# A change to a kernel

A Trainium2 kernel in raw Bass. Each change is traced through the code before it is run; then its result is given, and at the end why.

## The inputs

From the reference program:

~~~python
kernel_name = 'mk_gnn_resnorm_d4_gnn_r32_f0b73e'
~~~

The reference program's inputs, by name, type and shape:

~~~text
x: float32 [3125, 128]
src: int32 [100000]
dst: int32 [100000]
edge_attr_32: float32 [100000, 32]
edge_type_9: int32 [100000]
edge_weight: float32 [100000]
L0_gnn_W1: float32 [128, 128]
L0_gnn_b1: float32 [128]
L0_gnn_W2: float32 [128, 128]
L0_gnn_b2: float32 [128]
L1_gnn_Wq: float32 [128, 128]
L1_gnn_bq: float32 [128]
L1_gnn_Wk: float32 [128, 128]
L1_gnn_bk: float32 [128]
L1_gnn_Wv: float32 [128, 128]
L1_gnn_bv: float32 [128]
L1_gnn_We: float32 [32, 128]
L1_gnn_Wskip: float32 [128, 128]
L1_gnn_bskip: float32 [128]
L1_gnn_W1: float32 [128, 128]
L1_gnn_b1: float32 [128]
L1_gnn_W2: float32 [128, 128]
L1_gnn_b2: float32 [128]
L3_gnn_weights: float32 [3, 18, 128, 128]
L3_gnn_biases: float32 [3, 18, 128]
~~~

## The kernel

This version passes the check below. Parts that the changes do not touch are left out, as marked.

~~~python
from contextlib import ExitStack
import numpy as np
import concourse.bass as bass
from concourse import mybir
ALU = mybir.AluOpType
ACT = mybir.ActivationFunctionType
F32 = mybir.dt.float32
I32 = mybir.dt.int32
U16 = mybir.dt.uint16
BF16 = mybir.dt.bfloat16
AX = mybir.AxisListType
P = 128
D = 128
# ... lines 14 to 20 left out
CHUNK = 5
# ... lines 22 to 24 left out
GROUP = 8
SLOTS = 64
RING = SLOTS // GROUP
EARLY = 2
ROUNDS = -(-PAIRS // (2 * GROUP))
PAIRS_PAD = ROUNDS * 2 * GROUP
# ... lines 31 to 45 left out
REGIONS = 4
# ... lines 47 to 49 left out
W_WAYS = 4
W_GROUPS = -(-(TILES + WINDOWS - 1) // GROUP)
# ... lines 52 to 55 left out
SCAT = 17
# ... lines 57 to 72 left out
    def sb(self, name, shape, dt=F32):
        return self.stack.enter_context(self.nc.sbuf_tensor(name, shape, dt))
    def sem(self, name):
        s = self.nc.alloc_semaphore(name)
        Memory.spent.append(s)
        return s
class Chain:
    def __init__(self, eng, sem, start=0):
        self.eng, self.sem, self.start, self.n = eng, sem, start, 0
# ... lines 82 to 87 left out
def load_and_record(nc, S, dram, w):
    with ExitStack() as stack:
# ... lines 90 to 96 left out
        filled, loaded, placed = m.sem("filled"), m.sem("loaded"), m.sem("placed")
# ... lines 98 to 100 left out
        blank, raw_in, in_place, turned, kept = m.sem("w_blank"), m.sem("raw_in"), S["w_in_place"], m.sem("w_turned"), m.sem("w_kept")
# ... lines 102 to 258 left out
def scatter_records(nc, S, name, target, attr_from=None, attr_to=None):
    with ExitStack() as stack:
        m = Memory(nc, stack)
        place = m.sb(name + "_place", [P, 2 * SCAT], I32)
# ... lines 263 to 332 left out
    def __init__(self, m, S, name, per, pair_blocks, outputs, stored=False):
# ... lines 334 to 337 left out
        self.rows = m.sb(name + "_rows", [P, pair_blocks, P * REC])
        self.fields = self.rows[:, :, :].rearrange("p b (e r) -> p b e r", r=REC)
        self.nodes = m.sb(name + "_nodes", [P, self.cols]) if stored else None
# ... lines 341 to 356 left out
def index_stage(nc, S, dram, tag, node_field, records, specs, send=None):
    with ExitStack() as stack:
# ... lines 359 to 369 left out
        order, built, turned, kept, filed, saved = (m.sem(tag + n) for n in (
# ... lines 371 to 377 left out
        def _(pool):
# ... lines 379 to 392 left out
            for k, s in enumerate(stairs):
                pool.wait_ge(tiled, k + 1)
                pool.nop(nofuse=True)
                for c in range(s.blocks):
                    pool.indirect_dma_start(out=s.rows[:, c, :], out_offset=None, in_=whole,
                                            in_offset=bass.IndirectOffsetOnAxis(ap=s.tile_i[:, c:c + 1], axis=0)).then_inc(got[k], 16)
# ... lines 399 to 524 left out
def sort_by_block(nc, S, dram):
# ... lines 526 to 528 left out
    with ExitStack() as stack:
# ... lines 530 to 541 left out
        before = m.sb("sb_before", [ROWS3, 1])
        base_i = m.sb("sb_basei", [ROWS3, TILES], I32)
        digits = m.sb("sb_digits", [ROWS3, TILES], BF16)
        place = m.sb("sb_place", [P, TILES])
        order, ready, marked, added, asked, told, split, spread, ranked, chose = (m.sem("sb_" + n) for n in (
# ... lines 547 to 634 left out
        pool.indirect_dma_start(out=dram["rec_by_src"], out_offset=bass.IndirectOffsetOnAxis(ap=S["pos"][:, c:c + 1], axis=0),
                                in_=S["rec"][:, c * REC:(c + 1) * REC], in_offset=None).then_inc(S["sent"], 16)
# ... lines 637 to 639 left out
def link_nodes(nc, S, dram):
    WHOLE, REST = divmod(W_GROUPS, W_WAYS)
    MAIN = KEYS // 16 * 16
    with ExitStack() as stack:
# ... lines 644 to 649 left out
        brought, laid = m.sem("ln_brought"), m.sem("ln_laid")
        paired, cleared, blank, marked = (m.sem("ln_" + n) for n in ("paired", "cleared", "blank", "marked"))
        heated = [m.sem(f"ln_heated{q}") for q in range(W_WAYS)]
        evicted, saved = ([m.sem(f"ln_{n}{r}") for r in range(REGIONS)] for n in ("evicted", "saved"))
# ... lines 654 to 656 left out
        def _(pool):
# ... lines 658 to 660 left out
            for c in range(PAIR_BLOCKS):
# ... lines 662 to 665 left out
                pool.indirect_dma_start(out=feats[:, :], out_offset=None, in_=tiles,
                                        in_offset=bass.IndirectOffsetOnAxis(ap=S["dst_tile"][:, c:c + 1], axis=0)).then_inc(brought, 16)
# ... lines 668 to 739 left out
def linked_sum(nc, S, dram, tag, which, weights=None, biases=None):
    WAYS = 4
    with ExitStack() as stack:
        m = Memory(nc, stack)
        links = m.sb(tag + "_links", [P, WAYS, ROWS])
        landed = [m.sem(f"{tag}_landed{q}") for q in range(WAYS)]
# ... lines 746 to 809 left out
def gather_sum(nc, S, dram, tag, name, table, index, second=None):
    width, WAYS = D, 4
    GROUPS = -(-PAIRS // GROUP)
    TILE_GROUPS = -(-TILES // GROUP)
    WHOLE, REST = divmod(GROUPS, RING)
# ... lines 815 to 817 left out
    got, landed = S["got"], S["landed"]
    with ExitStack() as stack:
        m = Memory(nc, stack)
        hot = m.sb(tag + "_hot", [P, WAYS, GROUP, P])
        summed, heated = ([m.sem(f"{tag}_{n}{q}") for q in range(WAYS)] for n in ("summed", "hot"))
        cleared, numbered = m.sem(tag + "_cleared"), m.sem(tag + "_numbered")
        loc, ps = S[name + "_loc"], S["ps"]
        iota = ps[:, 7 * BANK:7 * BANK + P]
        area = ps[:, 7 * BANK + P:7 * BANK + P + PIECE]
        if back:
            y = m.sb(tag + "_y", [P, 2, HW])
            product, biased = m.sem(tag + "_product"), m.sem(tag + "_biased")
            saved = [m.sem(f"{tag}_saved{k}") for k in range(2)]
# ... lines 831 to 836 left out
            fetched, stored, carried, ready, climbing, tiled, got_rows, stepped, flipped, listed, order, packed, built, flat, placed, filed = (
# ... lines 838 to 849 left out
        def size(n):
            return min(GROUP, PAIRS - n * GROUP)
        def keep_rows(eng, k, first, last):
# ... lines 853 to 855 left out
            if last == BLOCKS:
                eng.wait_ge(saved[k], 16 * ((BLOCKS + 1 - k) // 2))
# ... lines 858 to 879 left out
        def _(act):
            if back:
                keep_rows(act, 1, 0, ROWS_BEFORE)
                for n, (array, k, lo, hi) in enumerate(flats):
                    act.wait_ge(flat, n + 1)
                    act.activation(array[:, lo:hi], free[:, 0:hi - lo], ACT.Copy).then_inc(placed, 1)
                keep_rows(act, 1, ROWS_BEFORE, BLOCKS)
                act.wait_ge(placed, len(flats))
        @block.gpsimd
        def _(pool):
# ... lines 890 to 895 left out
            for g in range(0 if back else EARLY, TILE_GROUPS):
                if back and g == ROWS_AT + RING:
                    pool.wait_ge(tiled, 1)
                    pool.nop(nofuse=True)
                    for c in range(s.blocks):
                        pool.indirect_dma_start(out=s.rows[:, c, :], out_offset=None, in_=by_src,
                                                in_offset=bass.IndirectOffsetOnAxis(ap=s.tile_i[:, c:c + 1], axis=0)).then_inc(got_rows, 16)
# ... lines 903 to 906 left out
                for c in range(g * GROUP, min((g + 1) * GROUP, TILES)):
                    slot = (c + shift * GROUP) % SLOTS
                    pool.indirect_dma_start(out=got[:, slot * D:(slot + 1) * D], out_offset=None, in_=table,
                                            in_offset=bass.IndirectOffsetOnAxis(ap=index[:, c:c + 1], axis=0)).then_inc(landed[slot // GROUP], 16)
            if back:
                pool.wait_ge(placed, len(flats))
                for k in range(2):
                    pool.wait_ge(saved[k], 16 * ((BLOCKS + 1 - k) // 2))
                for g in range(EARLY):
# ... lines 916 to 918 left out
                    for c in range(g * GROUP, (g + 1) * GROUP):
                        slot = (c + TILE_GROUPS * GROUP) % SLOTS
                        pool.indirect_dma_start(out=got[:, slot * D:(slot + 1) * D], out_offset=None, in_=second[0],
                                                in_offset=bass.IndirectOffsetOnAxis(ap=second[1][:, c:c + 1], axis=0)).then_inc(landed[slot // GROUP], 16)
        @block.vector
        def _(dve):
# ... lines 925 to 928 left out
            def compare(q, start):
                dve.tensor_tensor(hot[:, q], iota[:, :].unsqueeze(1).to_broadcast([P, GROUP, P]),
                                  loc[:, bass.ds(start, GROUP)].unsqueeze(2).to_broadcast([P, GROUP, P]), ALU.is_equal).then_inc(heated[q], 1)
            def bias(b):
                if b >= 2:
                    dve.wait_ge(saved[b % 2], 16 * (b // 2))
                for k in range(PIECES):
                    dve.wait_ge(product, b * PIECES + k + 1)
# ... lines 937 to 990 left out
            else:
# ... lines 992 to 995 left out
                for k in range(REST):
                    dve.wait_ge(summed[k % WAYS], (WHOLE * RING + k) // WAYS + 1)
                    compare(k % WAYS, start_of(WHOLE, k))
        @block.tensor
        def _(pe):
# ... lines 1001 to 1004 left out
            def landed_group(i, k, lands, pairs=GROUP):
# ... lines 1006 to 1008 left out
                pe.wait_ge(heated[q], i * (RING // WAYS) + (k // WAYS + 1))
                if lands:
                    ring = (k + shift) % RING
                    pe.wait_ge(landed[ring], i * (16 * GROUP) + (earlier[ring] + 16 * lands))
# ... lines 1013 to 1018 left out
            def rows_of(b, n):
                pe.wait_ge(heated[n % WAYS], n // WAYS + 1)
                for k in range(PIECES):
                    if b or k:
                        pe.wait_ge(biased, b * PIECES + k)
                    pe.matmul(area, S["x_t"][:, b * D:(b + 1) * D], S["ms_w"][:, HW + k * PIECE:HW + (k + 1) * PIECE],
                              start=True, stop=True).then_inc(product, 1)
            def flatten(n):
# ... lines 1027 to 1032 left out
                pe.wait_ge(placed, n + 1)
# ... lines 1034 to 1057 left out
    dve.nop(nofuse=True)
# ... lines 1059 to 1070 left out
def mlp_layer(nc, S, dram, tag, first):
    with ExitStack() as stack:
# ... lines 1073 to 1083 left out
        averaged, turned, kept, hidden, active, product, biased, gelued, rooted, order, normed = (
            m.sem(f"{tag}_{n}") for n in ("averaged", "turned", "kept", "hidden", "active", "product", "biased",
# ... lines 1086 to 1096 left out
        def _(dve):
            link = Chain(dve, order)
            def average(c):
# ... lines 1100 to 1102 left out
                if c >= 2:
                    dve.wait_ge(turned, c - 1)
# ... lines 1105 to 1110 left out
            for c in range(CHUNKS):
# ... lines 1112 to 1114 left out
                dve.wait_ge(product, c + 1)
# ... lines 1116 to 1128 left out
        def _(pool):
            sent, last_sent = part_of(tag)
            each = -(-(last_sent - sent) // CHUNKS)
            for c in range(CHUNKS):
                for sem, some in ((turned, each - 2 * (each // 3)), (hidden, each // 3), (product, each // 3)):
# ... lines 1134 to 1138 left out
        def _(pe):
            def turn(c):
# ... lines 1141 to 1144 left out
                last.then_inc(turned, 1)
            turn(0)
            for c in range(CHUNKS):
                pe.wait_ge(kept, c + 1)
# ... lines 1149 to 1159 left out
                last.then_inc(product, 1)
        @block.scalar
        def _(act):
            def keep(c):
                act.wait_ge(turned, c + 1)
                act.activation(agg_t[:, c % 2, :], ps[:, 0:CW], ACT.Copy).then_inc(kept, 1)
# ... lines 1166 to 1177 left out
def mlp_and_linked_sum(nc, S, dram, weights, biases):
    WAYS, WIDE = 4, 4
# ... lines 1180 to 1183 left out
    with ExitStack() as stack:
# ... lines 1185 to 1191 left out
        landed = [m.sem(f"f_landed{q}") for q in range(WAYS)]
        eased = m.sem("f_eased")
        cleared, summed, turned, kept, hidden, active, product, biased, gelued, varied, rooted, order, normed = (
            m.sem("f_" + n) for n in ("cleared", "summed", "turned", "kept", "hidden", "active", "product", "biased",
# ... lines 1196 to 1205 left out
        def rows(name, c):
            return S[name][:, chunks[c][0] * D:chunks[c][1] * D]
        def load(eng, b, lo, hi):
            if b < BLOCKS:
                if b >= WAYS:
                    eng.wait_ge(summed, b - WAYS + 1)
                eng.dma_start(links[b % WAYS][:, lo:hi], table[b * P:(b + 1) * P, lo:hi]).then_inc(landed[b % WAYS], 16)
# ... lines 1213 to 1229 left out
        def _(act):
            def keep(c):
                act.wait_ge(turned, c + 1)
                act.activation(agg_t[:, 0:width(c)], area(c), ACT.Copy).then_inc(kept, 1)
# ... lines 1234 to 1255 left out
        def _(pe):
            def turn(c):
# ... lines 1258 to 1261 left out
                last.then_inc(turned, 1)
            def widen(c):
                pe.wait_ge(kept, c + 1)
                pe.matmul(area(c), w1, agg_t[:, 0:width(c)], start=True, stop=True).then_inc(hidden, 1)
            def narrow(c):
# ... lines 1267 to 1269 left out
                last.then_inc(product, 1)
            def gather(b):
                pe.wait_ge(landed[b % WAYS], 32 * (b // WAYS + 1))
# ... lines 1273 to 1292 left out
        def _(dve):
# ... lines 1294 to 1297 left out
            for c, (lo, hi) in enumerate(chunks):
                n, now = hi - lo, t[:, 0:width(c)]
                dve.wait_ge(product, c + 1)
# ... lines 1301 to 1320 left out
def project(nc, S, dram):
    with ExitStack() as stack:
        m = Memory(nc, stack)
        x_t = m.sb("qkv_xT", [P, 2, CW])
        kv = m.sb("qkv_kv", [P, 2, CHUNK, 2 * D])
        turned, kept, product, split, drained = (m.sem("qkv_" + n) for n in ("turned", "kept", "product", "split", "drained"))
        saved = [m.sem(f"qkv_saved{k}") for k in range(2)]
# ... lines 1328 to 1331 left out
        def _(pool):
            first, last = part_of("project")
            for n in range(last - first):
                pool.wait_ge(product, max(1, n * BLOCKS // (last - first)))
                pool.nop(nofuse=True)
                send_some(pool, S, dram, first + n, first + n + 1)
        @block.scalar
        def _(act):
            for c in range(CHUNKS):
                act.wait_ge(turned, c + 1)
                if c >= 2:
                    act.wait_ge(product, (c - 1) * CHUNK)
                act.activation(x_t[:, c % 2, :], ps[:, 0:CW], ACT.Copy).then_inc(kept, 1)
            act.wait_ge(kept, CHUNKS)
        @block.tensor
        def _(pe):
            def turn(c):
                if c:
                    pe.wait_ge(kept, c)
                for b in range(CHUNK):
                    last = pe.transpose(ps[:, b * D:(b + 1) * D], S["x"][:, (c * CHUNK + b) * D:(c * CHUNK + b + 1) * D], S["ident"][:, :])
                last.then_inc(turned, 1)
            turn(0)
            for c in range(CHUNKS):
                if c + 1 < CHUNKS:
                    turn(c + 1)
                else:
                    pe.wait_ge(kept, c + 1)
                for b in range(CHUNK):
                    if c:
                        pe.wait_ge(drained, (c - 1) * CHUNK + b + 1)
                    pe.matmul(outs[:, b, :], x_t[:, c % 2, b * D:(b + 1) * D], S["w_qkvs"][:, :], start=True, stop=True).then_inc(product, 1)
        @block.vector
        def _(dve):
            for c in range(CHUNKS):
                if c >= 2:
                    dve.wait_ge(saved[c % 2], (c // 2) * 16)
                for b in range(CHUNK):
                    at = (c * CHUNK + b) * D
                    dve.wait_ge(product, c * CHUNK + b + 1)
                    dve.tensor_tensor(S["q"][:, at:at + D], outs[:, b, 0:D], S["b_row"][:, 0:D], ALU.add)
                    dve.tensor_tensor(S["skip"][:, at:at + D], outs[:, b, 3 * D:4 * D], S["b_row"][:, 3 * D:4 * D], ALU.add)
                    last = dve.tensor_tensor(kv[:, c % 2, b, :], outs[:, b, D:3 * D], S["b_row"][:, D:3 * D], ALU.add)
                    last.then_inc(drained, 1)
                dve.wait_ge(drained, (c + 1) * CHUNK)
                dve.engine_nop().then_inc(split, 1)
        @block.sync
        def _(sp):
            for c in range(CHUNKS):
                sp.wait_ge(split, c + 1)
                sp.dma_start(dram["kv"][c * (CHUNK * P):(c + 1) * (CHUNK * P), :].rearrange("(b p) d -> p b d", p=P),
                             kv[:, c % 2]).then_inc(saved[c % 2], 16)
            for k in range(2):
# ... lines 1385 to 1396 stand in the diff
        locr = m.sb("sc_locr", [1, WAYS, STEP * P])
        hot_t = m.sb("sc_hotT", [P, WAYS, STEP * P])
        prod = m.sb("sc_prod", [P, 2, STEP * D])
        landed, featured, placed, turned, kept, heated, product, added, multiplied, scored, saved = (
            [m.sem(f"sc_{n}{h}") for h in range(WAYS)] for n in ("landed", "featured", "placed", "turned",
            "kept", "heated", "product", "added", "multiplied", "scored", "saved"))
        spread = [m.sem(f"sc_spread{h}") for h in range(WAYS)]
        cleared = m.sem("sc_cleared")
        ps = S["ps"]
        block = stack.enter_context(nc.Block(no_gpsimd_drain=True))
        def size(n):
            return min(STEP, PAIRS - n * STEP)
        def times(q):
            return WHOLE + (q < TAIL)
        def qe(q):
            return ps[:, (q % 2) * 2 * BANK:(q % 2) * 2 * BANK + STEP * D]
        def feat(q):
            return ps[:, (q % 2) * 2 * BANK + BANK:(q % 2) * 2 * BANK + BANK + STEP * D]
        def turn(q):
            return ps[:, (4 + q % 2) * BANK:(4 + q % 2) * BANK + P]
        def spread_loc(q):
            return ps[:, (6 + q % 2) * BANK:(6 + q % 2) * BANK + STEP * P]
        def before_last(eng, sems, q, i):
            eng.wait_ge(sems[(q - 2) % WAYS], i + 1 + (q >= 2))
        @block.gpsimd
# ... lines 1422 to 1432 stand in the diff
            rows = P * PAIRS_PAD
# ... lines 1434 to 1442 stand in the diff
                sp.wait_ge(spread[q], i + 1)
                sp.dma_start(locr[0:1, q, :], dram["loc"][n * STEP:(n + 1) * STEP, :].rearrange("(a k) e -> a (k e)", a=1)).then_inc(placed[q], 16)
        @block.scalar
        def _(act):
            def turn_out(n):
                i, q = divmod(n, WAYS)
                act.wait_ge(turned[q], i + 2)
                before_last(act, product, q, i)
                act.activation(attr_t[:, q % 2, :], turn(q), ACT.Copy).then_inc(kept[q], 1)
            def store(n):
                i, q = divmod(n, WAYS)
                act.wait_ge(added[q], i + 2)
                act.dma_start(dram["ve"][n], kve[:, q, 1, :]).then_inc(saved[q], 16)
# ... lines 1456 to 1459 left out
                store(n)
            for q in range(WAYS):
                act.wait_ge(saved[q], 16 * times(q))
        @block.vector
        def _(dve):
            dve.memset(S["alpha"][:, :, :], 0.0).then_inc(cleared, 1)
            dve.wait_ge(cleared, 1)
            for q in range(WAYS):
                for s in (heated, added, scored, kept):
                    dve.sem_inc(s[q], 1)
            def heat(i, q):
# ... lines 1471 to 1482 stand in the diff
                dve.tensor_tensor(prod[:, q % 2, :].rearrange("p (k d) -> p k d", d=D), qe(q).rearrange("p (k d) -> p k d", d=D),
                                  kve[:, q, 0, :].rearrange("p (k d) -> p k d", d=D), ALU.mult).then_inc(multiplied[q], 1)
# ... lines 1485 to 1504 stand in the diff
        def _(pe):
            for q in range(WAYS):
                pe.sem_inc(turned[q], 1)
                pe.sem_inc(product[q], 1)
                pe.sem_inc(spread[q], 1)
            def spread_row(i, q):
                pe.wait_ge(placed[q], (i + 1) * 16)
                before_last(pe, heated, q, i)
                pe.matmul(spread_loc(q), S["ones"][0:1, :], locr[0:1, q, :], start=True, stop=True).then_inc(spread[q], 1)
            def step(i, q):
                start = i * (WAYS * STEP) + q * STEP
                _, cols = nc.values_load_multi_w_load_instructions(
                    S["dst_steps"][0:1, bass.ds(start + PAIR_COLS, STEP)], engines=[mybir.EngineType.PE], min_val=0,
                    max_val=(BLOCKS - 1) * D, skip_runtime_bounds_check_because="block numbers are counts of blocks")
                pe.wait_ge(featured[q], (i + 1) * 16)
                before_last(pe, kept, q, i)
                pe.transpose(turn(q), attr[:, q, :], S["ident"][:, :]).then_inc(turned[q], 1)
                before_last(pe, scored, q, i)
                pe.wait_ge(heated[q], i + 2)
                for j in range(STEP):
                    pe.matmul(qe(q)[:, j * D:(j + 1) * D], hot_t[:, q, j * P:(j + 1) * P],
                              S["q"][:, bass.ds(cols[j], D)], start=True, stop=True)
                pe.wait_ge(kept[q], i + 2)
                pe.matmul(feat(q), attr_t[:, q % 2, :], S["w_e"][:, :], start=True, stop=True).then_inc(product[q], 1)
            for q in range(2):
                spread_row(0, q)
            with pe.Fori(0, WHOLE) as i:
                for q in range(WAYS):
                    step(i, q)
                    if q + 2 < WAYS:
                        spread_row(i, q + 2)
                    else:
                        spread_row(i + 1, q + 2 - WAYS)
            for q in range(TAIL):
                step(WHOLE, q)
                if q + 2 < TAIL:
                    spread_row(WHOLE, q + 2)
def softmax_and_weigh(nc, S, dram):
    L = PAIRS_PAD
    HR = HEADS * PAIR_BLOCKS
# ... lines 1545 to 1556 stand in the diff
        over = m.sb("mx_over", [HEADS, 2, P])
        cross = m.sb("mx_cross", [HEADS, P + 1])
        into = m.sb("mx_into", [P, HEADS])
        turned, kept, stored, loaded, order, asked, told, ready, exped, shared, done = (m.sem("mx_" + n) for n in (
            "turned", "kept", "stored", "loaded", "order", "asked", "told", "ready", "exped", "shared", "done"))
        tallied, logged, weighted = (m.sem("mx_" + n) for n in ("tallied", "logged", "weighted"))
        guard = m.sb("mx_guard", [P, 1])
        divided, refilled = ([m.sem(f"mx_{n}{h}") for h in range(HEADS)] for n in ("divided", "refilled"))
        ps = S["ps"]
        flat_alpha = dram["alpha"].rearrange("h b e -> h (b e)")
        TURN_AT, FIRST = 4, 3
        WAYS, FACED = 6, 3
        OWN = GROUP - FACED
        GROUPS = -(-PAIRS // GROUP)
        WHOLE, REST = divmod(GROUPS, WAYS)
        ve = m.sb("wv_ve", [P, WAYS, GROUP, D])
        hot = m.sb("wv_hot", [P, WAYS, GROUP, P])
        landed, summed, heated, weighed = ([m.sem(f"wv_{n}{q}") for q in range(WAYS)] for n in ("landed", "summed", "hot", "weighed"))
        cleared, numbered, added, apart = (m.sem("wv_" + n) for n in ("cleared", "numbered", "added", "apart"))
# ... lines 1576 to 1583 left out
        def _(pe):
            for q in range(WAYS):
                pe.sem_inc(summed[q], 1)
            for n in range(HR):
                h, c = divmod(n, PAIR_BLOCKS)
                if n >= 4:
                    pe.wait_ge(kept, n - 3)
                pe.transpose(ps[:, (n % 4) * BANK:(n % 4) * BANK + P], S["alpha"][:, h, c * P:(c + 1) * P], S["ident"][:, :]).then_inc(turned, 1)
# ... lines 1592 to 1598 left out
            for n in range(HR):
# ... lines 1600 to 1604 left out
                pe.transpose(turned_back(n), turn[:, n, :], S["ident"][:, :]).then_inc(turned, 1)
            pe.wait_ge(cleared, 2)
            def group(i, q):
                columns = load_columns(nc, S, mybir.EngineType.PE, "dst", 1, start_of(i, q))
                pe.wait_ge(heated[q], i + 1)
                pe.wait_ge(faced[q], i + 1)
                pe.wait_ge(weighed[q], i + 1)
                for j in range(GROUP):
                    last = pe.matmul(ps[:, bass.ds(columns[j], D)], hot[:, q, j, :], ve[:, q, j, :],
                                     start=False, stop=True, skip_group_check=True)
                last.then_inc(summed[q], 1)
            with pe.Fori(0, WHOLE) as i:
# ... lines 1617 to 1630 left out
        def _(act):
            for n in range(HR):
                act.wait_ge(turned, n + 1)
                act.activation(turn[:, n, :], ps[:, (n % 4) * BANK:(n % 4) * BANK + P], ACT.Copy,
                               scale=float(HEAD) ** -0.5).then_inc(kept, 1)
            for h in range(HEADS):
                act.wait_ge(ready, h + 1)
                act.activation(back[:, h, :], score[:, h, :], ACT.Exp).then_inc(exped, 1)
# ... lines 1639 to 1641 left out
            for h in range(HEADS):
                act.wait_ge(weighted, h + 1)
                act.activation(score[:, h, :], score[:, h, :], ACT.Exp).then_inc(shared, 1)
# ... lines 1645 to 1655 left out
            for n in range(HR):
                h, c = divmod(n, PAIR_BLOCKS)
                act.wait_ge(turned, HR + n + 1)
# ... lines 1659 to 1662 left out
            for q in range(WAYS):
                act.wait_ge(faced[q], WHOLE + (q < REST))
        @block.sync
        def _(sp):
            for h in range(HEADS):
                sp.wait_ge(kept, (h + 1) * PAIR_BLOCKS)
# ... lines 1669 to 1671 left out
            for h in range(HEADS):
                sp.dma_start(score[:, h, :], flat_alpha[h, 0:P * L].rearrange("(p c) -> p c", p=P)).then_inc(loaded, 16)
            def bring(n):
                i, q = divmod(n, WAYS)
                sp.wait_ge(summed[q], i + 1)
                sp.dma_start(ve[:, q].rearrange("p (s k) d -> p s (k d)", s=2), dram["ve"][2 * n:2 * n + 2, :, :].rearrange("s e x -> e s x")).then_inc(landed[q], 16)
            for n in range(WAYS):
                bring(n)
            for h in range(HEADS):
                sp.wait_ge(shared, h + 1)
                sp.dma_start(flat_alpha[h, 0:P * L].rearrange("(p c) -> p c", p=P), score[:, h, :]).then_inc(divided[h], 16)
            for h in range(HEADS):
                sp.wait_ge(divided[h], 16)
                sp.dma_start(turn[:, h * PAIR_BLOCKS:(h + 1) * PAIR_BLOCKS, :],
                             dram["alpha"][h].rearrange("(c p) e -> p c e", p=P)).then_inc(refilled[h], 16)
            for n in range(WAYS, GROUPS):
                bring(n)
# ... lines 1689 to 1702 stand in the diff
            def forward(a):
                return a
            def backward(a):
                return a[:, ::-1]
            link(dve.tensor_tensor_scan(open_b[:, :], node_b[:, :], node_b[:, :], 0.0, ALU.add, ALU.min))
            link(dve.tensor_tensor_scan(backward(open_a[:, :]), backward(node_a[:, :]), backward(node_a[:, :]), 0.0, ALU.add, ALU.min))
            link(dve.tensor_tensor_scan(open_s[:, :], same[:, :], same[:, :], 1.0, ALU.mult, ALU.min))
            dve.wait_ge(loaded, 16 * HEADS)
            for h in range(HEADS):
                link(dve.scalar_tensor_tensor(score[:, h, :], bad[:, :], -BIG, score[:, h, :], ALU.mult, ALU.add))
            def carried(way, turn_back, edge, src, out, none, meet, add):
                run = backward if turn_back else forward
                last = 0 if turn_back else L - 1
                for h in range(HEADS):
                    link(dve.tensor_tensor_scan(run(out[:, h, :]), run(edge[:, :]), run(src[:, h, :]), none, meet, add))
# ... lines 1718 to 1730 left out
            def carry(h, kept, of, meet, add):
                link(dve.scalar_tensor_tensor(of[:, h, :], kept[:, :], into[:, h:h + 1], of[:, h, :], meet, add))
            stops = ends[:, HEADS:2 * HEADS]
            link(dve.tensor_scalar_mul(stops, anyc[:, 0:1].to_broadcast([P, HEADS]), -BIG))
            carried(0, False, node_b, score, top, -BIG, ALU.add, ALU.max)
            for h in range(HEADS):
                carry(h, open_b, top, ALU.add, ALU.max)
            link(dve.tensor_scalar_mul(stops, anyc[:, 1:2].to_broadcast([P, HEADS]), -BIG))
            carried(1, True, node_a, top, back, -BIG, ALU.add, ALU.max)
            for h in range(HEADS):
                carry(h, open_a, back, ALU.add, ALU.max)
                link(dve.tensor_tensor(score[:, h, :], score[:, h, :], back[:, h, :], ALU.subtract))
# ... lines 1743 to 1745 left out
            carried(2, False, same, back, top, 0.0, ALU.mult, ALU.add)
            for h in range(HEADS):
                carry(h, open_s, top, ALU.mult, ALU.add)
            link(dve.tensor_scalar_mul(stops, anyc[:, 1:2].to_broadcast([P, HEADS]), -BIG))
            carried(3, True, node_a, top, back, -BIG, ALU.add, ALU.max)
            for h in range(HEADS):
                carry(h, open_a, back, ALU.add, ALU.max)
                dve.engine_nop().then_inc(tallied, 1)
            for h in range(HEADS):
                dve.wait_ge(logged, h + 1)
                dve.tensor_tensor(score[:, h, :], score[:, h, :], back[:, h, :], ALU.subtract).then_inc(weighted, 1)
            dve.wait_ge(weighted, HEADS)
            dve.wait_ge(turned, HR)
            dve.wait_ge(kept, HR)
# ... lines 1760 to 1762 left out
            def mark(i, q):
                dve.wait_ge(summed[q], i + 1)
                dve.tensor_tensor(hot[:, q, 0:OWN, :], iota[:, :].unsqueeze(1).to_broadcast([P, OWN, P]),
                                  S["dst_loc"][:, bass.ds(start_of(i, q), OWN)].unsqueeze(2).to_broadcast([P, OWN, P]), ALU.is_equal).then_inc(heated[q], 1)
            def weigh(i, q):
                cols = bass.ds(start_of(i, q), GROUP)
                dve.wait_ge(landed[q], (i + 1) * 16)
# ... lines 1770 to 1788 left out
            for q in range(WAYS):
                dve.wait_ge(summed[q], WHOLE + (q < REST) + 1)
            dve.tensor_tensor(S["skip"][:, :], S["skip"][:, :], ps[:, 0:BLOCKS * D], ALU.add).then_inc(added, 1)
            dve.wait_ge(added, 1)
def residual_norm(nc, S, dram, tag, light, out=None):
    with ExitStack() as stack:
# ... lines 1795 to 1799 left out
        varied, rooted, order, normed, saved = (m.sem(f"{tag}_{n}") for n in ("varied", "rooted", "order", "normed", "saved"))
# ... lines 1801 to 1829 left out
        if out is not None:
            @block.sync
            def _(sp):
                whole, cut = (BLOCKS - 1) * P, BLOCKS // 2
                for lo, hi in ((0, cut), (cut, BLOCKS - 1)):
                    sp.wait_ge(normed, hi)
                    sp.dma_start(out[lo * P:hi * P, :].rearrange("(b p) d -> p b d", p=P),
                                 S["x"][:, lo * D:hi * D].rearrange("p (b d) -> p b d", d=D)).then_inc(saved, 16)
                sp.wait_ge(normed, BLOCKS)
                sp.dma_start(out[whole:N, :], S["x"][0:N - whole, (BLOCKS - 1) * D:]).then_inc(saved, 16)
                sp.wait_ge(saved, 48)
def norm_and_messages(nc, S, dram):
    AREAS = 4
    LISTED_AT, FLAT_AT = 3, 5
    with ExitStack() as stack:
# ... lines 1845 to 1849 left out
        turned, kept, product, biased = (m.sem("ms_" + n) for n in ("turned", "kept", "product", "biased"))
        saved = [m.sem(f"ms_saved{k}") for k in range(3)]
        carried, packed, built, flat, placed = (m.sem("ms_" + k) for k in ("carried", "packed", "built", "flat", "placed"))
# ... lines 1853 to 1862 left out
        def keep_rows(eng, b):
            eng.wait_ge(biased, (b + 1) * PIECES)
            eng.dma_start(dram["y_forward"][b * P:(b + 1) * P, :], y[:, b % 3, :]).then_inc(saved[b % 3], 16)
        @block.sync
        def _(sp):
# ... lines 1868 to 1871 left out
            for k in range(3):
                sp.wait_ge(saved[k], 16 * ((BLOCKS + 2 - k) // 3))
# ... lines 1874 to 1882 left out
        def _(act):
            def keep(c):
                act.wait_ge(turned, c + 1)
                act.activation(S["x_t"][:, c * CW:(c + 1) * CW], ps[:, 0:CW], ACT.Copy).then_inc(kept, 1)
# ... lines 1887 to 1892 left out
            for b in range(BLOCKS):
# ... lines 1894 to 1897 left out
                if b == FLAT_AT:
                    act.wait_ge(flat, 1)
                    act.activation(S["d_msg"][:, :], flattening, ACT.Copy).then_inc(placed, 1)
                if b % 2:
                    keep_rows(act, b)
            act.wait_ge(placed, 1)
        @block.tensor
        def _(pe):
            def turn(c):
                pe.wait_ge(normed, (c + 1) * CHUNK)
                if c:
                    pe.wait_ge(kept, c)
                for b in range(CHUNK):
                    last = pe.transpose(ps[:, b * D:(b + 1) * D], S["x"][:, c * CW + b * D:c * CW + (b + 1) * D], S["ident"][:, :])
                last.then_inc(turned, 1)
# ... lines 1913 to 1920 left out
            for b in range(BLOCKS):
                if b % CHUNK == 0:
                    pe.wait_ge(kept, b // CHUNK + 1)
                for k in range(PIECES):
# ... lines 1925 to 1927 left out
                    pe.matmul(area(n), S["x_t"][:, b * D:(b + 1) * D], S["ms_w"][:, k * PIECE:(k + 1) * PIECE],
                              start=True, stop=True).then_inc(product, 1)
# ... lines 1930 to 1934 left out
        def _(dve):
# ... lines 1936 to 1969 left out
            for b in range(BLOCKS):
# ... lines 1971 to 1974 left out
                if b >= 3:
                    dve.wait_ge(saved[b % 3], 16 * (b // 3))
                for k in range(PIECES):
                    n = b * PIECES + k
                    dve.wait_ge(product, n + 1)
# ... lines 1980 to 1986 left out
def gnn_kernel(nc, ins, out):
    def scratch(name, shape, dt=F32):
        return nc.dram_tensor(name, shape, dt, kind="Internal").ap()
    dram = {
# ... lines 1991 to 1993 left out
        "linked": scratch("linked", [2, WINDOWS, KEYS, P]), "loc": scratch("loc", [PAIR_COLS, P]),
        "node": scratch("node", [PAIR_COLS * P + P]), "src_firsts": scratch("src_firsts", [TILES]), "kv": scratch("kv", [ROWS, 2 * D]),
        "ve": scratch("ve", [PAIRS_PAD // 4, P, 4 * D]), "alpha": scratch("alpha", [HEADS, PAIR_COLS, P]),
# ... lines 1997 to 1999 left out
    with ExitStack() as stack:
        m = Memory(nc, stack)
        S = {
# ... lines 2003 to 2005 left out
            "dst_loc": m.sb("dst_loc", [P, PAIR_COLS]), "d_src": m.sb("d_src", [P, PAIR_COLS], I32),
# ... lines 2007 to 2013 left out
        with ExitStack() as first:
# ... lines 2015 to 2020 left out
            with nc.If(unsorted > 0):
                for eng in (nc.gpsimd, nc.scalar, nc.tensor, nc.vector, nc.sync):
                    eng.nop(nofuse=True)
# ... lines 2024 to 2026 left out
            with ExitStack() as joined:
# ... lines 2028 to 2031 left out
                S["win_steps"] = j.sb("win_steps", [1, (2 * W_BLOCKS + SPLIT_BLOCKS) * P], I32)
                S["dst_tile"] = j.sb("pair_tiles", [P, PAIR_BLOCKS], I32)
                index_stage(nc, S, dram, "ix", 1, dram["rec_by_dst"],
                            [("win", NODES, W_BLOCKS, [(S["win_lo"], "low"), (S["win_key"], "key"), (S["win_w"], "weight")]),
                             ("dst", P, PAIR_BLOCKS, [(S["dst_loc"], "local"), (S["d_src"], "source")], True)],
                            send="index")
                link_nodes(nc, S, dram)
            linked_sum(nc, S, dram, "l0", 0)
            mlp_layer(nc, S, dram, "m0", True)
        Memory.clear(nc)
        S["skip"] = m.sb("skip", [P, BLOCKS * D])
# ... lines 2043 to 2050 stand in the diff
                project(nc, S, dram)
                scores(nc, S, dram)
            softmax_and_weigh(nc, S, dram)
        Memory.clear(nc)
        tables = [dram[k].rearrange("n (r d) -> (n r) d", d=D) for k in ("y_forward", "y_back")]
        with ExitStack() as last:
            r = Memory(nc, last)
            S["src_loc"] = r.sb("src_loc", [P, PAIR_COLS])
            S["d_msg"], S["s_msg"] = (r.sb(n, [P, TILES], I32) for n in ("d_msg", "s_msg"))
            S["src_steps"] = r.sb("src_steps", [1, 3 * PAIR_COLS], I32)
            S["got"], S["landed"] = r.sb("got", [P, SLOTS * D]), [r.sem(f"landed{q}") for q in range(RING)]
# ... lines 2062 to 2088 left out
~~~

## The check

Each version is built for the chip and then run in the instruction-level simulator with its race detector on. The run must end, and the outputs must be finite and agree with the reference within bounds. A version can fail by a data race, a semaphore race, a deadlock, NaN or inf, wrong values, a read of memory that it has not written, or a refusal by the build. The simulator fills memory that was never written with NaN and refuses most reads of bytes that still belong to an earlier tile.

## Change 1, to the kernel above

~~~diff
--- before.py
+++ after.py
@@ -1385,12 +1385,12 @@
                 sp.wait_ge(saved[k], 16 * ((CHUNKS + 1 - k) // 2))
 def scores(nc, S, dram):
     STEP = P // EDGE_DIM
-    WAYS = 6
+    WAYS, RUNS = 6, 2
     STEPS = -(-PAIRS // STEP)
     WHOLE, TAIL = divmod(STEPS, WAYS)
     with ExitStack() as stack:
         m = Memory(nc, stack)
-        kv = m.sb("sc_kv", [P, WAYS, STEP, 2 * D])
+        kv = m.sb("sc_kv", [P, RUNS * WAYS, STEP, 2 * D])
         kve = m.sb("sc_kve", [P, WAYS, 2, STEP * D])
         attr = m.sb("sc_attr", [P, WAYS, STEP * EDGE_DIM])
         attr_t = m.sb("sc_attrT", [P, 2, P])
@@ -1422,11 +1422,12 @@
         def _(pool):
             for n in range(WHOLE * WAYS + TAIL):
                 i, q = divmod(n, WAYS)
-                pool.wait_ge(added[q], i + 1)
-                pool.nop(nofuse=True)
+                if i >= RUNS:
+                    pool.wait_ge(added[q], i + 2 - RUNS)
+                    pool.nop(nofuse=True)
                 for j in range(size(n)):
                     c = n * STEP + j
-                    pool.indirect_dma_start(out=kv[:, q, j, :], out_offset=None, in_=dram["kv"],
+                    pool.indirect_dma_start(out=kv[:, (i % RUNS) * WAYS + q, j, :], out_offset=None, in_=dram["kv"],
                                             in_offset=bass.IndirectOffsetOnAxis(ap=S["d_src"][:, c:c + 1], axis=0)).then_inc(landed[q], 16)
         @block.sync
         def _(sp):
@@ -1434,9 +1435,10 @@
             for n in range(STEPS):
                 i, q = divmod(n, WAYS)
                 if n == 4 * WAYS:
-                    for name, a in (("before", dram["node"][0:rows]), ("node", dram["node"][1:1 + rows]), ("after", dram["node"][2:2 + rows]),
-                                    ("place", dram["loc"].rearrange("b e -> (b e)")[0:rows])):
-                        sp.dma_start(S["mx_" + name][:, :], a.rearrange("(p c) -> p c", p=P)).then_inc(S["noded"], 16)
+                    here, behind = (dram["node"][k:k + rows].rearrange("(p c) -> p c", p=P) for k in (0, PAIRS_PAD))
+                    sp.dma_start(S["mx_node"][:, 0:PAIRS_PAD], here).then_inc(S["noded"], 16)
+                    sp.dma_start(S["mx_node"][:, PAIRS_PAD:PAIRS_PAD + 2], behind[:, 0:2]).then_inc(S["noded"], 16)
+                    sp.dma_start(S["mx_place"][:, :], dram["loc"].rearrange("b e -> (b e)")[0:rows].rearrange("(p c) -> p c", p=P)).then_inc(S["noded"], 16)
                 sp.wait_ge(turned[q], i + 1)
                 sp.dma_start(attr[:, q, :].rearrange("p (k d) -> p k d", d=EDGE_DIM),
                              dram["attr_pairs"][n * STEP:(n + 1) * STEP, :, :].rearrange("k e d -> e k d")).then_inc(featured[q], 16)
@@ -1471,12 +1473,13 @@
                 dve.wait_ge(spread[q], i + 2)
                 dve.wait_ge(product[q], i + 1)
                 dve.tensor_scalar(hot_t[:, q, :], spread_loc(q), S["part"][:, 0:1], None, ALU.is_equal).then_inc(heated[q], 1)
-            def score(i, q, saves, pairs=STEP):
+            def score(i, q, saves, pairs=STEP, run=0):
+                kv_now = kv[:, run * WAYS + q]
                 dve.wait_ge(landed[q], i * (16 * STEP) + 16 * pairs)
                 dve.wait_ge(product[q], i + 2)
                 if saves is not None:
                     dve.wait_ge(saved[q], saves * 16)
-                dve.tensor_tensor(kve[:, q].rearrange("p a (k d) -> p k a d", d=D), kv[:, q].rearrange("p k (a d) -> p k a d", a=2),
+                dve.tensor_tensor(kve[:, q].rearrange("p a (k d) -> p k a d", d=D), kv_now.rearrange("p k (a d) -> p k a d", a=2),
                                   feat(q).rearrange("p (k d) -> p k d", d=D).unsqueeze(2).to_broadcast([P, STEP, 2, D]),
                                   ALU.add).then_inc(added[q], 1)
                 dve.wait_ge(added[q], i + 2)
@@ -1485,20 +1488,22 @@
                 dve.wait_ge(multiplied[q], i + 1)
                 dve.tensor_reduce(S["alpha"][:, :, bass.ds(i * (WAYS * STEP) + q * STEP, STEP)].rearrange("p a k -> p k a"),
                                   prod[:, q % 2, :].rearrange("p (k a c) -> p k a c", a=HEADS, c=HEAD), AX.X, ALU.add).then_inc(scored[q], 1)
-            def round_of(i, saves):
+            def round_of(i, saves, run):
                 heat(i, 0)
                 heat(i, 1)
                 for q in range(WAYS):
                     if q + 2 < WAYS:
                         heat(i, q + 2)
-                    score(i, q, saves)
-            round_of(0, None)
-            with dve.Fori(1, WHOLE) as i:
-                round_of(i, i)
+                    score(i, q, saves, run=run)
+            assert RUNS == 2 and WHOLE % 2
+            round_of(0, None, 0)
+            with dve.Fori(0, WHOLE // 2) as i:
+                round_of(i * 2 + 1, i * 2 + 1, 1)
+                round_of(i * 2 + 2, i * 2 + 2, 0)
             for q in range(TAIL):
                 heat(WHOLE, q)
             for q in range(TAIL):
-                score(WHOLE, q, WHOLE, size(WHOLE * WAYS + q))
+                score(WHOLE, q, WHOLE, size(WHOLE * WAYS + q), run=WHOLE % 2)
             for q in range(WAYS):
                 dve.wait_ge(scored[q], times(q) + 1)
         @block.tensor
@@ -1545,12 +1550,13 @@
     with ExitStack() as stack:
         m = Memory(nc, stack)
         turn = m.sb("mx_turn", [P, HR, P])
-        node, node_b, node_a, loc = (S["mx_" + name] for name in ("node", "before", "after", "place"))
+        nodes, loc = S["mx_node"], S["mx_place"]
+        node_b, node_a = m.sb("mx_before", [P, L]), m.sb("mx_after", [P, L])
         bad = m.sb("mx_bad", [P, L])
         score = m.sb("mx_score", [P, HEADS, L])
         top = m.sb("mx_top", [P, HEADS, L])
         back = m.sb("mx_back", [P, HEADS, L])
-        open_b, open_a, open_s = node, m.sb("mx_openafter", [P, L]), loc
+        open_b, open_a, open_s = nodes[:, 0:L], m.sb("mx_openafter", [P, L]), loc
         ends = m.sb("mx_ends", [P, 2 * HEADS])
         anyc = m.sb("mx_any", [P, 2])
         same = m.sb("mx_same", [P, L])
@@ -1689,14 +1695,14 @@
         @block.vector
         def _(dve):
             link = Chain(dve, order)
-            dve.wait_ge(S["noded"], 16 * 4)
+            dve.wait_ge(S["noded"], 16 * 3)
             link(dve.memset(guard[:, :], 1e-16))
             link(dve.tensor_scalar(bad[:, :], loc[:, :], 0.0, None, ALU.is_lt))
             link(dve.tensor_scalar(loc[:, :], loc[:, :], float(P), None, ALU.is_ge))
             link(dve.tensor_tensor(bad[:, :], bad[:, :], loc[:, :], ALU.add))
-            link(dve.tensor_tensor(same[:, :], node_b[:, :], node[:, :], ALU.is_equal))
-            link(dve.tensor_tensor(node_b[:, :], node_b[:, :], node[:, :], ALU.not_equal))
-            link(dve.tensor_tensor(node_a[:, :], node_a[:, :], node[:, :], ALU.not_equal))
+            link(dve.tensor_tensor(same[:, :], nodes[:, 0:L], nodes[:, 1:L + 1], ALU.is_equal))
+            link(dve.tensor_tensor(node_b[:, :], nodes[:, 0:L], nodes[:, 1:L + 1], ALU.not_equal))
+            link(dve.tensor_tensor(node_a[:, :], nodes[:, 2:L + 2], nodes[:, 1:L + 1], ALU.not_equal))
             for k, edge in enumerate((node_b, node_a)):
                 link(dve.tensor_reduce(anyc[:, k:k + 1], edge[:, :], AX.X, ALU.max))
                 link(dve.tensor_scalar_mul(edge[:, :], edge[:, :], -BIG))
@@ -2043,8 +2049,8 @@
         with ExitStack() as layer:
             a = Memory(nc, layer)
             S["alpha"] = a.sb("alpha_cols", [P, HEADS, PAIR_COLS])
-            for name in ("before", "node", "after", "place"):
-                S["mx_" + name] = a.sb("mx_" + name, [P, PAIRS_PAD])
+            S["mx_node"] = a.sb("mx_node", [P, PAIRS_PAD + 2])
+            S["mx_place"] = a.sb("mx_place", [P, PAIRS_PAD])
             S["noded"] = a.sem("mx_noded")
             with ExitStack() as early:
                 S["q"] = Memory(nc, early).sb("q", [P, BLOCKS * D])
~~~

### Trace

1. Hunks in order.
 - `scores` header: `RUNS = 2`; `sc_kv` grows from WAYS to 12 slots per partition. The `landed` list stays at one semaphore per `h in range(WAYS)`.
 - Pool loop: no wait for rounds 0 and 1; afterwards `added[q]` at `i + 2 - RUNS`; destination slot `(i % RUNS) * WAYS + q`; still increments `landed[q]`.
 - Sync: three loads into `mx_node` (L+2 columns) and `mx_place`, on `noded`.
 - Vector `score`: reads `kv[:, run * WAYS + q]`; the loop is unrolled by two.
 - `softmax_and_weigh`: `node_b`, `node_a` become local tiles; `open_b` is a view of `mx_node`; the `noded` wait becomes 48; comparisons read shifted views.
 - Layer scope: `mx_before` and `mx_after` removed there; `mx_node` is two columns wider.

2. Slot reuse in `kv`. Vector first raises `added[q]` by one (`for s in (heated, added, scored, kept): dve.sem_inc(s[q], 1)`), and each `score(i, q)` adds one. After score(i-2) the count is 1 + (i-1) = i. Pool's wait for round i is `i + 2 - 2 = i`. Round 2 into run 0 waits for 2, so score(0, q) has read run 0. Round 3 waits for 3, so score(1, q) has read run 1. The tail waits for WHOLE, which is score(WHOLE-2). Does any gather overwrite unread data? Not if `score` itself read its data at the right time; the read of `kv_now` is the instruction that increments `added`.

3. Run parity on Vector. Round 0 uses run 0. The loop handles rounds 2i+1 in run 1 and 2i+2 in run 0. At i=0 these are 1 and 2; at the last trip, WHOLE-2 and WHOLE-1, since WHOLE is asserted odd. The tail uses `WHOLE % 2 = 1`, which equals Pool's `i % RUNS` there. The `saves` argument equals the round number, as before. PAIRS is set in a line left out, so whether the assertion holds is not visible. Parities agree.

4. Partial tail. A short last step gathers only `size(n)` rows, while `score` reads all STEP. Slots of run 1 were filled in full by round 1 and later odd rounds when WHOLE is at least 3, so the unused rows hold older finite data. For WHOLE = 1 they would be unwritten, but the sync line `if n == 4 * WAYS` and the loop structure suggest many rounds; the exact count is not printed.

5. Counting on `landed[q]`. Before the change, Pool waited `added[q] >= i + 1`, meaning score(i-1, q) had finished, and that score had waited for `landed[q]` at all of its round's increments. Hence only one round's gathers could be in flight on a given `landed[q]`. The removed wait carried that property too, beyond protecting the slot.

6. What now orders them? Take q = 0 with STEP gathers per round. Round 0 issues STEP gathers, each `.then_inc(landed[q], 16)`, into slot 0. Pool passes q = 1..5 with no wait, then round 1 issues STEP more into slot 6, again on `landed[0]`, with no wait at all. Vector's `score(0, 0)` has `dve.wait_ge(landed[q], i * (16 * STEP) + 16 * pairs)`, which is 16·STEP. Up to 32·STEP increments may be outstanding, so increments of round 1 can fill a count that round 0 has not completed.

7. Does the gathers' common Pool queue close this? The Trainium skill's DMA page states that two DMAs in flight on one semaphore let a threshold be met by the later one's early engine completions, and asks for one semaphore per in-flight slot. It also states that descriptors start in order on one engine's queue but writes are not ordered, and nothing orders DMAs across the 16 engines. So queue order does not close it. `kv` has one slot per run while `landed` has one semaphore for both.

8. Does another wait in `score` cover it? `product[q]` comes from PE, which waits on `featured`, `kept`, `heated`, none tied to the gathers. `saved[q]` belongs to stores of `ve`. A middle trip is no better: round i+1 is released by `added[q] >= i+1`, i.e. score(i-1), while round i may still be landing and score(i) waiting. The ambiguity recurs in every steady round, and its consequence would be a read of `kv_now` unordered with the gather still writing it.

9. `mx_node`. Partition p gets columns 0..L-1 from `node[p*L + c]` and columns L, L+1 from `node[(p+1)*L + 0, 1]`. Views 0:L, 1:L+1, 2:L+2 thus equal the old before, node, after. The last element read is index rows+1, the same as the old `2:2 + rows`. Three loads give 48 = `16 * 3`, and that wait is the full total, so sharing `noded` is unambiguous.

10. `open_b` writes over `nodes[:, 0:L]` only after `same`, `node_b` and `node_a` were computed on the `link` chain. `node_b` and `node_a` are written in full before their first reads in the reductions. Operand starts at 4-byte offsets are element aligned. These close.

11. Space. `sc_kv` grows by 6·STEP·2·D·4 bytes per partition, and two L-column tiles leave that scope. The totals depend on constants left out, so no sum can be formed.

12. Weighing. Slot reuse, parity and the softmax shift trace correctly. The standing fault is `landed[q]`: rounds i and i+1 both increment it while the wait for round i is pending. It needs no unusual schedule to be unordered, and it occurs already at rounds 0 and 1. The wait with ambiguous increments comes before the possible stale read of `kv`, so a semaphore race is the forecast; a data race on `kv` ranks second, and space third.

Verdict before the run: it fails with a semaphore race (chance of passing: 13 in 100).

### Result

The version failed with a semaphore race.

~~~text
SemaphoreRace: DVE (I-9967) waits for semaphore $109 sc_landed0 >= 64, which can be met by Pool (I-5302) (incremented it to 16), Pool (I-5305) (incremented it to 32), Pool (I-5308) (incremented it to 48), Pool (I-5311) (incremented it to 64) and also by Pool (I-5311) (incremented it to 64), Pool (I-5374) (incremented it to 80), Pool (I-5377) (incremented it to 96), Pool (I-5380) (incremented it to 112): on hardware the wait may pass after either.
~~~

## Trying a fix

Steps 6 and 7 found this: `sc_landed0 >= 64` is `score(0, 0)`; Pool's 16 to 64 are round 0's four gathers, 80 to 112 belong to round 1. Each run needs its own semaphore and round count; restoring the one-round wait would undo the change.

~~~diff
--- before.py
+++ after.py
@@ -1401,4 +1401,5 @@
             [m.sem(f"sc_{n}{h}") for h in range(WAYS)] for n in ("landed", "featured", "placed", "turned",
             "kept", "heated", "product", "added", "multiplied", "scored", "saved"))
+        landed += [m.sem(f"sc_landed{h}") for h in range(WAYS, RUNS * WAYS)]
         spread = [m.sem(f"sc_spread{h}") for h in range(WAYS)]
         cleared = m.sem("sc_cleared")
@@ -1429,5 +1430,5 @@
                     c = n * STEP + j
                     pool.indirect_dma_start(out=kv[:, (i % RUNS) * WAYS + q, j, :], out_offset=None, in_=dram["kv"],
-                                            in_offset=bass.IndirectOffsetOnAxis(ap=S["d_src"][:, c:c + 1], axis=0)).then_inc(landed[q], 16)
+                                            in_offset=bass.IndirectOffsetOnAxis(ap=S["d_src"][:, c:c + 1], axis=0)).then_inc(landed[(i % RUNS) * WAYS + q], 16)
         @block.sync
         def _(sp):
@@ -1474,7 +1475,7 @@
                 dve.wait_ge(product[q], i + 1)
                 dve.tensor_scalar(hot_t[:, q, :], spread_loc(q), S["part"][:, 0:1], None, ALU.is_equal).then_inc(heated[q], 1)
-            def score(i, q, saves, pairs=STEP, run=0):
+            def score(i, q, saves, trip, run, pairs=STEP):
                 kv_now = kv[:, run * WAYS + q]
-                dve.wait_ge(landed[q], i * (16 * STEP) + 16 * pairs)
+                dve.wait_ge(landed[run * WAYS + q], trip * (16 * STEP) + 16 * pairs)
                 dve.wait_ge(product[q], i + 2)
                 if saves is not None:
@@ -1489,5 +1490,5 @@
                 dve.tensor_reduce(S["alpha"][:, :, bass.ds(i * (WAYS * STEP) + q * STEP, STEP)].rearrange("p a k -> p k a"),
                                   prod[:, q % 2, :].rearrange("p (k a c) -> p k a c", a=HEADS, c=HEAD), AX.X, ALU.add).then_inc(scored[q], 1)
-            def round_of(i, saves, run):
+            def round_of(i, saves, trip, run):
                 heat(i, 0)
                 heat(i, 1)
@@ -1495,14 +1496,14 @@
                     if q + 2 < WAYS:
                         heat(i, q + 2)
-                    score(i, q, saves, run=run)
+                    score(i, q, saves, trip, run)
             assert RUNS == 2 and WHOLE % 2
-            round_of(0, None, 0)
+            round_of(0, None, 0, 0)
             with dve.Fori(0, WHOLE // 2) as i:
-                round_of(i * 2 + 1, i * 2 + 1, 1)
-                round_of(i * 2 + 2, i * 2 + 2, 0)
+                round_of(i * 2 + 1, i * 2 + 1, i, 1)
+                round_of(i * 2 + 2, i * 2 + 2, i + 1, 0)
             for q in range(TAIL):
                 heat(WHOLE, q)
             for q in range(TAIL):
-                score(WHOLE, q, WHOLE, size(WHOLE * WAYS + q), run=WHOLE % 2)
+                score(WHOLE, q, WHOLE, WHOLE // RUNS, WHOLE % RUNS, size(WHOLE * WAYS + q))
             for q in range(WAYS):
                 dve.wait_ge(scored[q], times(q) + 1)
~~~

Round i + 2 is the next to use round i's semaphore, and Pool issues it only after `score(i, q)` raised `added[q]`, hence after its landed wait. The earlier rounds on that semaphore number 0, i, i + 1 and `WHOLE // RUNS` at the four places, matching Pool. Six more semaphores are needed; the full total is not printed, though the 256 on the core, of which some are reserved, likely suffice. A fault in the rewritten softmax could still have been hidden, which is the larger remaining risk. Chance of passing: 83 in 100.

The patched version passed the check.

The run confirms that separate semaphores and per-run counts remove the race in the simulator, and that nothing behind it fails there; the patched version was not run on a chip. The patch cures the fault: each `landed` slot is used again only after its wait. Two rounds may still overlap, and nothing of the change is given up beyond six more semaphores. The `mx_node` hunks passed only together with the rest.

## Why change 1 failed

An increment that a wait did not count is safe when it is ordered after the wait, or after the increments that the wait counted; round 1's gathers were ordered after neither. The Trainium skill's DMA page asks for one semaphore per in-flight slot. Before the change, `pool.wait_ge(added[q], i + 1)` supplied that order. That page reports stale reads on trn2 in this pattern, so on a chip `kv_now` could be read before its rows land (not run here).

The trace in hindsight. The forecast was right, and steps 5 to 7 decided it: step 5 saw what the removed wait had carried, step 6 set 64 awaited against up to 128 outstanding, and step 7 ruled out queue order.

Step 8's list of the PE waits leaves out `before_last(pe, scored, q, i)`. That wait follows the score of another `q`, so it does not order the gathers on `landed[q]`, and the conclusion stands.

Steps 3, 4 and 11 left the assertion, the number of rounds and the space total open, because the constants are not printed. The patched version keeps run parity, slot reuse and the `mx_node` shift unchanged and passed, which settles those doubts for the build and the simulator. The data race on `kv` ranked second would be the same fault's consequence, and the patched version does not have it.

To carry over. When a change deepens a DMA ring by relaxing the wait that frees a slot, check whether that wait also kept a shared completion semaphore to one round in flight; if so, each in-flight slot that is waited for alone needs its own semaphore and its own count, unless something else orders the later increments after that wait or after the increments that it counted.
